# A change to a kernel

A Trainium2 kernel in Tile for eight cores. Each change is traced through the code before it is run; then its result is given, and at the end why.

## The inputs

The reference program's inputs, by name, type and shape, before any split over the cores:

~~~text
x: bfloat16 [1, 384, 384, 128]
L0_conv_norm_g: bfloat16 [128]
L0_conv_norm_b: bfloat16 [128]
L0_conv_Wl: bfloat16 [128, 128]
L0_conv_bl: bfloat16 [128]
L0_conv_Wlg: bfloat16 [128, 128]
L0_conv_blg: bfloat16 [128]
L0_conv_Wr: bfloat16 [128, 128]
L0_conv_br: bfloat16 [128]
L0_conv_Wrg: bfloat16 [128, 128]
L0_conv_brg: bfloat16 [128]
L0_conv_onorm_g: bfloat16 [128]
L0_conv_onorm_b: bfloat16 [128]
L0_conv_Wout: bfloat16 [128, 128]
L0_conv_bout: bfloat16 [128]
L0_conv_Wg: bfloat16 [128, 128]
L0_conv_bg: bfloat16 [128]
L1_conv_W_left: bfloat16 [128, 128]
L1_conv_b_left: bfloat16 [128]
L1_conv_W_right: bfloat16 [128, 128]
L1_conv_b_right: bfloat16 [128]
L1_conv_W_gate: bfloat16 [128, 128]
L1_conv_b_gate: bfloat16 [128]
L1_conv_W_eq: bfloat16 [128, 128]
L1_conv_b_eq: bfloat16 [128]
L1_conv_W_out: bfloat16 [128, 128]
L1_conv_b_out: bfloat16 [128]
L1_conv_ln_scale: bfloat16 [128]
L1_conv_ln_bias: bfloat16 [128]
~~~

## The kernel

This version passes the check below.

~~~python
import contextlib
from concourse import mybir
from concourse.kernels.custom_comms.operand import get_peer_info
from concourse.libnrt import PhysicalAddress, logical_to_physical_core_id
from concourse.masks import make_identity
BF = mybir.dt.bfloat16
F32 = mybir.dt.float32
I32 = mybir.dt.int32
ALU = mybir.AluOpType
ACT = mybir.ActivationFunctionType
GROUPS = [list(range(8))]
ENG = mybir.EngineType
ORDERED = {ENG.PE, ENG.Activation, ENG.DVE, ENG.Pool}
N = 384
C = 128
ROWS = 48
NB = 4
RB = 12
EPS = 1e-5
MAGIC = 0x5F3759DF
NZ = 6
def input_shard_spec():
    return {"x": (None, ("core_a", "core_b", "hbm"), None, None)}
def _pa(arm, rank):
    logical = arm.logical - arm.logical % 8 + rank
    return PhysicalAddress.from_phys(logical_to_physical_core_id(logical, arm.node_id_4), node_id=arm.node_id_4)
def _variance(E, pool, st, v, n, tag):
    d = pool.tile([128, n], F32, tag=tag + "d", name=tag + "d")
    m = pool.tile([128, n], F32, tag=tag + "m", name=tag + "m")
    return [
        lambda: E.tensor_tensor(d, st[:, :, 1], st[:, :, 4], ALU.subtract),
        lambda: E.scalar_tensor_tensor(m, st[:, :, 2], EPS * C, st[:, :, 5], ALU.add, ALU.add),
        lambda: E.scalar_tensor_tensor(d, d, 0.25, d, ALU.mult, ALU.mult),
        lambda: E.scalar_tensor_tensor(v, m, 1.0 / C, d, ALU.mult, ALU.add),
    ]
def _rsqrt(E, pool, v, rstd, n, tag):
    i = pool.tile([128, n], I32, tag=tag + "i", name=tag + "i")
    y = pool.tile([128, n], F32, tag=tag + "y", name=tag + "y")
    t = pool.tile([128, n], F32, tag=tag + "t", name=tag + "t")
    def newton(out):
        return [
            lambda: E.tensor_tensor(t, y, y, ALU.mult),
            lambda: E.scalar_tensor_tensor(t, t, -0.5, v, ALU.mult, ALU.mult),
            lambda: E.scalar_tensor_tensor(out, t, 1.5, y, ALU.add, ALU.mult),
        ]
    return [
        lambda: E.tensor_scalar(i, v.bitcast(I32), 1, None, ALU.logical_shift_right),
        lambda: E.tensor_scalar(y.bitcast(I32), i, -1, MAGIC, ALU.mult, ALU.add),
    ] + newton(y) + newton(rstd)
def _moments(E, pool, st, nm, rstd, n, tag):
    v = pool.tile([128, n], F32, tag=tag + "v", name=tag + "v")
    steps = _variance(E, pool, st, v, n, tag)
    return steps[:1] + [lambda: E.tensor_tensor(nm, st[:, :, 1], st[:, :, 4], ALU.add)] + steps[1:] + [
        lambda: E.tensor_scalar(nm, nm, -0.5, None, ALU.mult)] + _rsqrt(E, pool, v, rstd, n, tag)
def _weave(main, chain):
    main, chain = list(main), list(chain)
    n, done = len(main), 0
    for k, one in enumerate(main):
        one()
        upto = -(-len(chain) * (k + 1) // n)
        for step in chain[done:upto]:
            step()
        done = upto
    for step in chain[done:]:
        step()
class _Opened:
    def __init__(self, manager):
        self.manager = manager
        self.cc = manager.__enter__()
    def close(self):
        self.manager.__exit__(None, None, None)
def kernel(tc, ins, outs):
    nc = tc.nc
    x, out = ins["x"], outs[0]
    V, S, G, T = nc.vector, nc.scalar, nc.gpsimd, nc.tensor
    NP = ROWS // 2
    with contextlib.ExitStack() as es, contextlib.ExitStack() as es_p1:
        const = es.enter_context(tc.sbuf_pool(name="const", bufs=1))
        big = es.enter_context(tc.sbuf_pool(name="big", bufs=1))
        lrp = es.enter_context(tc.sbuf_pool(name="lrp", bufs=1))
        LB = 8 * 48 * RB * 2
        L = [lrp.tile([128, 8, 3, 16, RB], BF, name=f"L{b}", offset=b * LB) for b in range(NB)]
        Rr = big.tile([128, 48, 3, 8, NB, 4], BF, name="Rr")
        sx = const.tile([128, ROWS], F32, name="sx")
        p1 = es_p1.enter_context(tc.sbuf_pool(name="p1", bufs=2, reuse_waits="tile"))
        X = [p1.tile([128, 4, 3, 128], BF, name=f"X{k}", bufs=1) for k in range(ROWS // 4)]
        def xrow(r):
            return X[r // 4][:, r % 4]
        def load_x(k):
            nc.sync.dma_start(out=X[k].rearrange("p r s c -> p r (s c)"),
                              in_=x[0, 4 * k:4 * k + 4].rearrange("r (p s) c -> p r (s c)", s=3))
        load_x(0)
        ident = const.tile([128, 128], BF, name="ident")
        make_identity(nc, ident)
        ones = const.tile([128, 1], BF, name="ones")
        V.memset(ones, 1.0)
        Wcat = const.tile([128, 512], BF, name="Wcat")
        Wout = const.tile([128, 128], BF, name="Wout")
        Wg = const.tile([128, 128], BF, name="Wg")
        Wle = const.tile([128, 128], BF, name="Wle")
        Wgate = const.tile([128, 128], BF, name="Wgate")
        WrF = const.tile([128, 128], F32, name="WrF")
        WoC = const.tile([128, 128], BF, name="WoC")
        CC = const.tile([128, 128], BF, name="CC")
        lnsb = const.tile([128, 2, 128], BF, name="lnsb")
        vec = const.tile([128, 16], F32, name="vec")
        bo, bgx, ble, bgt, b384, bout1 = (vec[:, k:k + 1] for k in range(6))
        warm = const.tile([128, 1], BF, name="warm")
        S.activation(warm, ones, ACT.Sigmoid)
        groups = [(0, 2), (2, 4), (4, 8)] + [(8, 12)] + [(a, a + 6) for a in range(12, ROWS, 6)]
        gst = {}
        def group_of(r):
            return next(k for k, (a, e) in enumerate(groups) if a <= r < e)
        def stats_rows(rows):
            main, chain = [], []
            for r in rows:
                g = group_of(r)
                r0, r1 = groups[g]
                if g not in gst:
                    gst[g] = [p1.tile([128, 18] + k, F32, name=nme, bufs=4)
                              for nme, k in (("st", [6]), ("nm", []), ("rstd", []))]
                st, nm, rstd = gst[g]
                for s in range(3):
                    main.append(lambda o=st[:, (r - r0) * 3 + s], i=xrow(r)[:, s]: V.bn_stats(o, i))
                if r == r1 - 1:
                    nt = 3 * (r1 - r0)
                    chain += _moments(V, p1, st[:, 0:nt], nm[:, 0:nt], rstd[:, 0:nt], nt, f"a{nt}_")
            return main, chain
        for rows in (range(0, 2), range(2, 4)):
            main, chain = stats_rows(rows)
            if rows[0] == 0:
                _weave(main, [])
                first = chain
            else:
                _weave(main, first)
                first = chain
        with tc.sbuf_pool(name="prep", bufs=1) as pp, tc.psum_pool(name="prepp", bufs=1) as pps:
            vrow = pp.tile([2, 128], BF, name="vrow")
            raw = pp.tile([128, 4, 128], BF, name="raw")
            brow = pp.tile([1, 4, 128], BF, name="brow")
            for k, nme in enumerate(("norm_g", "norm_b")):
                nc.scalar.dma_start(out=vrow[k:k + 1, :], in_=ins["L0_conv_" + nme][None, :])
            for k, nme in enumerate(("Wl", "Wr", "Wlg", "Wrg")):
                (nc.sync if k % 2 else nc.scalar).dma_start(out=raw[:, k], in_=ins["L0_conv_" + nme][:, :])
            for k, nme in enumerate(("bl", "br", "blg", "brg")):
                (nc.sync if k % 2 else nc.scalar).dma_start(out=brow[:, k], in_=ins["L0_conv_" + nme][None, :])
            vps = pps.tile([128, 2], BF, name="vps")
            T.transpose(vps, vrow, ident[0:2, 0:2])
            vc = pp.tile([128, 2], F32, name="vc")
            V.tensor_copy(vc, vps)
            A0 = pp.tile([128, 128], BF, name="A0")
            G.affine_select(out=A0, in_=ident, pattern=[[0, 128]], compare_op=ALU.is_gt,
                            fill=-1.0, base=127, channel_multiplier=-1)
            M = pp.tile([128, 128], BF, name="M")
            V.tensor_scalar(M, A0, vc[:, 0:1], None, ALU.mult)
            V.tensor_copy(M[:, 127:128], vc[:, 1:2])
            e127 = pp.tile([1, 128], BF, name="e127")
            V.memset(e127, 0.0)
            V.memset(e127[:, 127:128], 1.0)
            wps = pps.tile([128, 512], F32, name="wps")
            T.matmul(wps, M, raw.rearrange("c g h -> c (g h)"), start=True, stop=False)
            T.matmul(wps, e127, brow.rearrange("c g h -> c (g h)"), start=False, stop=True)
            V.tensor_copy(Wcat, wps)
        for k in range(1, ROWS // 4):
            load_x(k)
        late = _late_loads(nc, p1, ins)
        with tc.psum_pool(name="ps1", bufs=2, reuse_waits="tile") as ps1:
            zbuf = [p1.tile([128, 6, 128], BF, name=f"z{k}", bufs=1) for k in range(NZ)]
            for zb in zbuf:
                G.memset(zb[:, :, 127:128], 1.0)
            def normalise(t):
                r = 2 * t
                g = group_of(r)
                st, nm, rstd = gst[g]
                z = zbuf[t % NZ]
                for k in range(6):
                    rr = r + k // 3
                    i = (rr - groups[g][0]) * 3 + k % 3
                    eng = V if t == 0 and k % 2 else G
                    eng.tensor_scalar(z[:, k, 0:127], xrow(rr)[:, k % 3, 0:127],
                                      nm[:, i:i + 1], rstd[:, i:i + 1], ALU.add, ALU.mult)
            zTs = {}
            def transpose(t):
                r = 2 * t
                z = zbuf[t % NZ]
                zfull = ps1.tile([128, 8, 128], BF, name="zps")
                zps = zfull[:, 0:6]
                sxp = zfull[:, 6:8].rearrange("p a b -> p (a b)").bitcast(F32)
                for k in range(6):
                    T.transpose(zps[:, k], z[:, k], ident)
                for k in range(6):
                    T.matmul(sxp[:, k // 3:k // 3 + 1], xrow(r + k // 3)[:, k % 3], ones,
                             start=(k % 3 == 0), stop=(k % 3 == 2))
                zTs[t] = p1.tile([128, 6, 128], BF, name="zT")
                S.copy(zTs[t], zps)
                S.copy(sx[:, r:r + 2], sxp[:, 0:2])
            def project(t, LRs):
                todo = []
                r = 2 * t
                def place(rr):
                    return (rr % RB % 3) * 4 + rr % RB // 3
                def gated(o, a, g):
                    V.tensor_tensor(o, a, g, ALU.mult)
                swap = place(r) > place(r + 1)
                p0, p1_ = sorted((place(r), place(r + 1)))
                for s in range(3):
                    pr = ps1.tile([128, 2, 512], F32, name="pr", bufs=3)
                    for q in range(2):
                        T.matmul(pr[:, q], zTs[t][:, 3 * (q ^ swap) + s], Wcat, start=True, stop=True)
                    sg = p1.tile([128, 2, 256], BF, name="sg", bufs=4)
                    S.activation(sg, pr[:, :, 256:512], ACT.Sigmoid)
                    lin = pr[:, :, 0:256]
                    if s == 2 or (s == 1 and t % 2):
                        lin = p1.tile([128, 2, 256], BF, name="lin", bufs=3)
                        S.copy(lin, pr[:, :, 0:256])
                    todo.append(lambda o=LRs[:, :, :, s, :, p0:p1_ + 1:p1_ - p0].rearrange("p l d h r -> p r (l d) h"),
                                a=lin.rearrange("p s (m h) -> p s m h", h=16),
                                g=sg.rearrange("p s (m h) -> p s m h", h=16): gated(o, a, g))
                return todo
            def announce(b):
                Rt = p1.tile([128, 8, 3, 16, RB], BF, name="Rt")
                return Rt, _Opened(tc.collective(replica_groups=GROUPS, shared_outs=[Rt, L[b]], sems=2))
            def exchange(b, LRs, opened):
                Rt, op = opened
                cc = op.cc
                inc = [cc.remote_dma_broadcast_einops(
                    dst.rearrange("p e s h r -> p e (s h r)"),
                    LRs[:, k].rearrange("p e s h r -> p e (s h r)"),
                    remote_sem=cc.sems[k], rearrange="R p S f -> S p R f")
                    for k, dst in ((1, Rt), (0, L[b]))]
                cc.wait_inc(cc.sems[1], inc[0], acquire=[Rt])
                cc.wait_inc(cc.sems[0], inc[1], acquire=[L[b]])
                op.close()
                return Rt
            def reorder(b, Rt):
                for sp, E in enumerate((G, V, S)):
                    (E.copy if E is S else E.tensor_copy)(
                        Rr[:, :, sp, :, b, :],
                        Rt[:, :, :, :, sp * 4:sp * 4 + 4].rearrange("p e s h u -> p (s h) e u"))
            LRs, Rts = {}, {}
            ahead, chain = 4, first
            with tc.manual_schedule(engines=ORDERED):
                normalise(0)
                for t in range(-2, NP):
                    if t >= 0 and t % 6 == 0:
                        LRs[t // 6] = p1.tile([128, 2, 8, 3, 16, RB], BF, name="LRs")
                    upto = min(ROWS, ahead + (4 if t < 1 else 2))
                    main, chain_next = stats_rows(range(ahead, upto))
                    ahead = upto
                    if t >= 0:
                        main += project(t, LRs[t // 6])
                    if 0 <= t + 1 < NP:
                        transpose(t + 1)
                    _weave(main, chain)
                    chain = chain_next
                    if 0 < t + 2 < NP:
                        normalise(t + 2)
                    if t >= 0 and t % 6 == 3:
                        opened = announce(t // 6)
                    if t >= 6 and t % 6 == 0:
                        Rts[t // 6 - 1] = exchange(t // 6 - 1, LRs[t // 6 - 1], opened)
                    if t >= 6 and t % 6 == 4:
                        reorder(t // 6 - 1, Rts[t // 6 - 1])
                Rts[NB - 1] = exchange(NB - 1, LRs[NB - 1], opened)
                _late_weights(nc, p1, ps1, late, ident, Wout, Wg, Wle, Wgate, WrF, WoC, CC, lnsb,
                              bo, bgx, ble, bgt, b384, bout1)
                reorder(NB - 1, Rts[NB - 1])
        es_p1.close()
        with tc.sbuf_pool(name="p2", bufs=2, reuse_waits="tile") as p2, \
                tc.psum_pool(name="ps2", bufs=1, reuse_waits="tile") as ps2:
            crs, css, stats, xrs, subs = {}, {}, {}, {}, {}
            P = [{} for _ in range(ROWS // 2)]
            def bank2():
                return ps2.tile([128, 2, 512], F32, name="mm", bufs=3)
            def einsum_group(b, i):
                if i == 0:
                    css[b] = p2.tile([128, 8, RB, 3, 16], BF, name="cs", bufs=1)
                sp, half = i // 2, i % 2
                ep = bank2()
                for hl in range(8):
                    h = half * 8 + hl
                    for s in range(3):
                        T.matmul(ep[:, hl // 4, hl % 4 * 96:hl % 4 * 96 + 96],
                                 Rr[:, s * 16 + h, sp].rearrange("p e b u -> p (e b u)"),
                                 L[b][:, :, s, h, :], start=(s == 0), stop=(s == 2))
                for c in range(2):
                    dst = css[b][:, :, :, sp, half * 8 + c * 4:half * 8 + c * 4 + 4].rearrange("p d r l -> p (d r) l")
                    src = ep[:, c, 0:384].rearrange("p (l f) -> p f l", l=4)
                    (V.tensor_copy if (b == 0 and c) else S.copy)(dst, src)
            def core_announce(b):
                crs[b] = p2.tile([128, 8, RB, 3, 16], BF, name="cr", bufs=3)
                return _Opened(tc.collective(replica_groups=GROUPS, shared_outs=[crs[b]], sems=1))
            def core_exchange(b, op):
                cs, cr, cc = css[b], crs[b], op.cc
                inc = cc.remote_dma_broadcast_einops(
                    cr.rearrange("p d r s h -> p d (r s h)"),
                    cs.rearrange("p d r s h -> p d (r s h)"),
                    remote_sem=cc.sems[0], rearrange="R p S f -> S p R f")
                cc.wait_inc(cc.sems[0], inc, acquire=[cr])
                op.close()
                stats[b] = (p2.tile([128, RB * 3, 6], F32, name="st2"),
                            p2.tile([128, RB * 3], F32, name="nm2"),
                            p2.tile([128, RB * 3], F32, name="rstd2"))
            dve, chains = [], []
            def core_stats(b, lo, hi):
                st, nm, rstd = stats[b]
                main = [lambda t=t: V.bn_stats(st[:, t], crs[b][:, :, t // 3, t % 3, :]) for t in range(lo, hi)]
                return main
            def core_moments(b, lo, hi):
                st, nm, rstd = stats[b]
                return _moments(V, p2, st[:, lo:hi], nm[:, lo:hi], rstd[:, lo:hi], hi - lo, "b")
            def where(t):
                k = t // 2
                return k // 3, k % 3, t % 2
            def load(k):
                b, sub = k // 3, k % 3
                xrs[k] = p2.tile([128, 4, 3, 128], BF, name="xr", bufs=3)
                i0 = RB * b + sub
                nc.sync.dma_start(out=xrs[k].rearrange("p r s c -> p r (s c)"),
                                  in_=x[0, i0:i0 + 10:3].rearrange("r (p s) c -> p r (s c)", s=3))
            def mm(W, rhs):
                ps = bank2()
                for q in range(2):
                    T.matmul(ps[:, q, 0:N], W, rhs[:, q], start=True, stop=True)
                return ps
            def stage_a(t):
                b, sub, rp = where(t)
                d = P[t]
                xps = ps2.tile([128, 2, 3, 128], BF, name="tp", bufs=2)
                for q in range(2):
                    for s in range(3):
                        T.transpose(xps[:, q, s], xrs[t // 2][:, rp * 2 + q, s], ident)
                d["xT"] = xT = p2.tile([128, 2, N], BF, name="xT", bufs=6)
                S.activation(xT, xps.rearrange("h q s p -> h q (s p)"), ACT.Identity, bias=bout1)
            def stage_g0(t):
                d = P[t]
                gp = mm(Wg, d["xT"])
                d["g"] = p2.tile([128, 2, N], BF, name="g_", bufs=5)
                S.activation(d["g"], gp[:, :, 0:N], ACT.Sigmoid, bias=bgx)
            def stage_n(t):
                b, sub, rp = where(t)
                st, nm, rstd = stats[b]
                P[t]["n"] = n_ = p2.tile([128, 2, 3, 128], BF, name="n_", bufs=3)
                for q in range(2):
                    pos = sub * 4 + rp * 2 + q
                    for s in range(3):
                        i = pos * 3 + s
                        G.tensor_scalar(n_[:, q, s].rearrange("p (e h) -> p e h", e=8), crs[b][:, :, pos, s, :],
                                        nm[:, i:i + 1], rstd[:, i:i + 1], ALU.add, ALU.mult)
            def stage_b(t):
                n_ = P[t]["n"]
                nps = ps2.tile([128, 2, 3, 128], BF, name="tp", bufs=2)
                for q in range(2):
                    for s in range(3):
                        T.transpose(nps[:, q, s], n_[:, q, s], ident)
                P[t]["nT"] = p2.tile([128, 2, N], BF, name="nT")
                S.copy(P[t]["nT"], nps.rearrange("h q s p -> h q (s p)"))
            def stage_c(t):
                d = P[t]
                zo = mm(Wout, d["nT"])
                d["sz"] = p2.tile([128, 2], F32, name="sz", bufs=3)
                d["zg"] = p2.tile([128, 2, N], BF, name="zg", bufs=7)
                for q in range(2):
                    dve.append(lambda q=q: V.scalar_tensor_tensor(
                        d["zg"][:, q], zo[:, q, 0:N], bo, d["g"][:, q], ALU.add, ALU.mult,
                        accum_out=d["sz"][:, q:q + 1]))
                d["x1"] = p2.tile([128, 2, N], BF, name="x1", bufs=7)
                dve.append(lambda: V.tensor_tensor(d["x1"], d["zg"], d["xT"], ALU.add))
            def stage_d(t):
                d = P[t]
                gt = mm(Wgate, d["x1"])
                gs = p2.tile([128, 2, N], BF, name="gs")
                S.activation(gs, gt[:, :, 0:N], ACT.Sigmoid, bias=bgt)
                le = mm(Wle, d["x1"])
                rsp = le[:, 1, N:N + 2]
                b, sub, rp = where(t)
                i0 = b * RB + sub + rp * 6
                T.matmul(rsp, WrF, sx[:, i0:i0 + 4:3], start=True, stop=False)
                T.matmul(rsp, WrF, d["sz"], start=False, stop=True)
                d["y"] = y = d["zg"]
                rs = p2.tile([128, 2], F32, name="rs")
                d["Wi"] = p2.tile([128, 2, 128], BF, name="Wi", bufs=5)
                dve.append(lambda: V.tensor_scalar(rs, rsp, b384, None, ALU.add))
                dve.append(lambda: V.scalar_tensor_tensor(y, le[:, :, 0:N], ble, gs, ALU.add, ALU.mult))
                for q in range(2):
                    dve.append(lambda q=q: V.tensor_scalar(d["Wi"][:, q], WoC, rs[:, q:q + 1], None, ALU.mult))
            def finals(t):
                d = P[t]
                fin = bank2()
                for q in range(2):
                    for s in range(3):
                        f = fin[:, q, s * 128:s * 128 + 128]
                        T.matmul(f, d["y"][:, q, s * 128:s * 128 + 128], d["Wi"][:, q], start=True, stop=False)
                        T.matmul(f, d["x1"][:, q, s * 128:s * 128 + 128], CC, start=False, stop=True)
                return fin
            def stage_e(t):
                k, rp = t // 2, t % 2
                if rp == 0:
                    subs[k] = (p2.tile([128, 6, 6], F32, name="st3"), p2.tile([128, 6], F32, name="sq"))
                st, sq = subs[k]
                fin = finals(t)
                for i in range(6):
                    f = fin[:, i // 3, i % 3 * 128:i % 3 * 128 + 128]
                    if rp == 0:
                        dve.append(lambda i=i, f=f: V.bn_stats(st[:, i], f))
                    else:
                        junk = p2.tile([128, 128], BF, name="junk")
                        S.activation(junk, f, ACT.Square, accum_out=sq[:, i:i + 1])
            def stage_f(k):
                st, sq = subs[k]
                v = p2.tile([128, 2, 6], F32, name="v3")
                rs3 = p2.tile([128, 12], F32, name="rs3")
                subs[k] = (rs3, p2.tile([128, 12, 128], BF, name="o", bufs=3))
                chains.extend(_variance(V, p2, st, v[:, 0], 6, "f"))
                chains.append(lambda: V.tensor_scalar(v[:, 1], sq, 1.0 / C, EPS, ALU.mult, ALU.add))
                chains.extend(_rsqrt(V, p2, v.rearrange("p a b -> p (a b)"), rs3, 12, "f"))
            def stage_g(t):
                rs3, o = subs[t // 2]
                rp = t % 2
                fin = finals(t)
                o = o[:, rp * 6:rp * 6 + 6]
                for q in range(2):
                    for s in range(3):
                        S.activation(o[:, q * 3 + s], fin[:, q, s * 128:s * 128 + 128], ACT.Copy,
                                     scale=rs3[:, rp * 6 + q * 3 + s:rp * 6 + q * 3 + s + 1])
            def stage_h(t):
                o = subs[t // 2][1][:, t % 2 * 6:t % 2 * 6 + 6]
                G.tensor_tensor(o, o, lnsb[:, 0:1].to_broadcast([128, 6, 128]), ALU.mult)
                G.tensor_tensor(o, o, lnsb[:, 1:2].to_broadcast([128, 6, 128]), ALU.add)
            def land_announce(k):
                if k % 2:
                    land = lrp.tile([128, 7, 4, N], BF, name=f"land{k}", offset=0)
                else:
                    land = p2.tile([128, 7, 4, N], BF, name="land", bufs=1)
                return land, _Opened(tc.collective(replica_groups=GROUPS, shared_outs=[land], sems=1, stream="land",
                                                   alternate_barrier_sems=True))
            def send(k, opened):
                o = subs[k][1].rearrange("p (r s) c -> p r (s c)", s=3)
                b, sub = k // 3, k % 3
                land, op = opened
                cc = op.cc
                def rows(r):
                    i0 = ROWS * r + RB * b + sub
                    return out[0, i0:i0 + 10:3].rearrange("u (p s) c -> p u (s c)", s=3)
                for arm in tc.SwitchCoreId([ENG.Pool, ENG.SP], n=128):
                    me = arm.logical % 8
                    if me == 0:
                        cc.wait_entry_barrier(synchronizes=[land])
                        total = sum(bin(get_peer_info(_pa(arm, r), arm.pa).peer_dma_mask).count("1")
                                    for r in range(1, 8))
                        cc.wait_inc(cc.sems[0], total, acquire=[land])
                        nc.sync.dma_start(out=rows(0), in_=o)
                        for r in range(1, 8):
                            nc.sync.dma_start(out=rows(r), in_=land[:, r - 1])
                    else:
                        peer = get_peer_info(arm.pa, _pa(arm, 0))
                        cc.remote_dma(land[:, me - 1], o, remote_sem=cc.sems[0],
                                      pid=peer.peer_pid, routing_id=peer.peer_routing_id,
                                      dma_engine_mask=peer.peer_dma_mask)
                op.close()
            LEAD = 4
            load(0)
            load(1)
            load(2)
            with tc.manual_schedule(engines=ORDERED):
                op = core_announce(0)
                for i in range(6):
                    einsum_group(0, i)
                core_exchange(0, op)
                op = core_announce(1)
                for t in range(LEAD):
                    stage_a(t)
                    if t:
                        stage_g0(t - 1)
                for i in range(6):
                    einsum_group(1, i)
                core_exchange(1, op)
                _weave(core_stats(0, 0, 12), [])
                _weave(core_stats(0, 12, 24), core_moments(0, 0, 12))
                stage_n(0)
                stage_n(1)
                dve.extend(core_stats(0, 24, 36))
                for t in range(NP + 9):
                    nb, i = t // 6 + 1, t % 6
                    if nb < NB and i < 4:
                        dve.extend(core_stats(nb, i * 9, i * 9 + 9))
                    if t < 2:
                        chains.extend(core_moments(0, t * 12 + 12, t * 12 + 24))
                    if nb < NB and i == 4:
                        chains.extend(core_moments(nb, 0, 36))
                    if t >= 8 and t % 2 == 0 and t // 2 - 4 < 12:
                        opened = land_announce((t - 8) // 2)
                    if 1 <= t < NP + 1:
                        stage_c(t - 1)
                    if 3 <= t < NP + 3:
                        stage_d(t - 3)
                    if t < NP:
                        stage_b(t)
                    if t + LEAD - 1 < NP:
                        stage_g0(t + LEAD - 1)
                    if t + LEAD < NP:
                        stage_a(t + LEAD)
                        if t % 2 == 1 and (t + LEAD) // 2 + 1 < 12:
                            load((t + LEAD) // 2 + 1)
                    if 7 <= t < NP + 7:
                        stage_g(t - 7)
                    if 4 <= t < NP + 4:
                        stage_e(t - 4)
                    if t >= 6 and t % 2 == 0 and t // 2 - 3 < 12:
                        stage_f(t // 2 - 3)
                    for i in range((t - 1) * 2, (t - 1) * 2 + 2):
                        if 0 <= i < 12:
                            einsum_group(2 + i // 6, i % 6)
                    _weave(dve, chains)
                    dve.clear()
                    chains.clear()
                    if t + 2 < NP:
                        stage_n(t + 2)
                    if 8 <= t < NP + 8:
                        stage_h(t - 8)
                    if t in (2, 5):
                        op = core_announce(t // 3 + 2)
                    if t in (4, 7):
                        core_exchange(t // 3 + 1, op)
                    if t >= 9 and t % 2 == 1:
                        send((t - 9) // 2, opened)
def _late_loads(nc, pp, ins):
    cols = ("L0_conv_onorm_g", "L0_conv_onorm_b", "L0_conv_bout", "L0_conv_bg", "L1_conv_b_left",
            "L1_conv_b_right", "L1_conv_b_gate", "L1_conv_b_eq", "L1_conv_b_out")
    vrow = pp.tile([9, 128], BF, name="vrow2", bufs=1)
    for k, nme in enumerate(cols):
        nc.sync.dma_start(out=vrow[k:k + 1, :], in_=ins[nme][None, :])
    w5 = pp.tile([128, 7, 128], BF, name="w5", bufs=1)
    for k, nme in enumerate(("L0_conv_Wout", "L0_conv_Wg", "L1_conv_W_left", "L1_conv_W_eq",
                             "L1_conv_W_gate", "L1_conv_W_out", "L1_conv_W_right")):
        nc.sync.dma_start(out=w5[:, k], in_=ins[nme][:, :])
    lnrow = pp.tile([1, 2, 128], BF, name="lnrow", bufs=1)
    nc.sync.dma_start(out=lnrow[:, 0], in_=ins["L1_conv_ln_scale"][None, :])
    nc.sync.dma_start(out=lnrow[:, 1], in_=ins["L1_conv_ln_bias"][None, :])
    return vrow, w5, lnrow
def _late_weights(nc, pp, pps, late, ident, Wout, Wg, Wle, Wgate, WrF, WoC, CC, lnsb,
                  bo, bgx, ble, bgt, b384, bout1):
    V, T = nc.vector, nc.tensor
    vrow, w5, lnrow = late
    psb = pps.tile([128, 8, 128], BF, name="zps").rearrange("p a b -> p (a b)")
    ps = psb.bitcast(F32)
    T.transpose(psb[:, 0:9], vrow, ident[0:9, 0:9])
    vb = pp.tile([128, 9], BF, name="vb")
    V.tensor_copy(vb, psb[:, 0:9])
    vc = pp.tile([128, 9], F32, name="vc2")
    V.tensor_copy(vc, vb)
    og, ob, bout0, bg0, bl1, br1, bgate1, beq1, bo1 = (vc[:, k:k + 1] for k in range(9))
    onesr = pp.tile([1, 128], BF, name="onesr")
    V.memset(onesr, 1.0)
    T.matmul(ps[:, 256:512], onesr, lnrow.rearrange("a b c -> a (b c)"), start=True, stop=True)
    V.tensor_copy(lnsb, ps[:, 256:512].rearrange("p (b c) -> p b c", b=2))
    V.tensor_scalar(Wout, w5[:, 0], og, None, ALU.mult)
    V.tensor_copy(Wg, w5[:, 1])
    V.tensor_tensor(Wle, w5[:, 2], w5[:, 3], ALU.add)
    V.tensor_copy(Wgate, w5[:, 4])
    V.tensor_copy(WrF, w5[:, 6])
    for k, (W, j) in enumerate(((w5[:, 0], 1), (Wg, 8), (Wle, 8), (Wgate, 8))):
        T.matmul(ps[:, 64 + k:65 + k], W, vb[:, j:j + 1], start=True, stop=True)
    V.tensor_tensor(bo, ps[:, 64:65], bout0, ALU.add)
    V.tensor_tensor(bgx, bg0, ps[:, 65:66], ALU.subtract)
    V.tensor_tensor(ble, bl1, beq1, ALU.add)
    V.tensor_tensor(ble, ble, ps[:, 66:67], ALU.subtract)
    V.tensor_tensor(bgt, bgate1, ps[:, 67:68], ALU.subtract)
    V.tensor_scalar(b384, br1, float(N), None, ALU.mult)
    V.tensor_copy(bout1, bo1)
    V.tensor_scalar(CC, ident, -1.0 / C, None, ALU.add)
    woT = pp.tile([128, 128], BF, name="woT")
    T.transpose(psb[:, 0:128], w5[:, 5], ident)
    V.tensor_copy(woT, psb[:, 0:128])
    T.matmul(ps[:, 128:256], woT, CC, start=True, stop=True)
    V.tensor_copy(WoC, ps[:, 128:256])
~~~

## The check

Each version is built for the chip and then run in the instruction-level simulator with its race detector on. The run must end, and the outputs must be finite and agree with the reference within bounds. A version can fail by a data race, a semaphore race, a deadlock, NaN or inf, wrong values, a read of memory that it has not written, or a refusal by the build. The simulator fills memory that was never written with NaN and refuses most reads of bytes that still belong to an earlier tile. Tile gives a tile its slot at its first write; tiles of one tag take their slots in the order in which the code first writes them, while other ready work may be reordered; a deadlock over slots is found when the kernel is built.

## Change 1, to the kernel above

~~~diff
--- before.py
+++ after.py
@@ -176,7 +176,7 @@
                 for k in range(6):
                     rr = r + k // 3
                     i = (rr - groups[g][0]) * 3 + k % 3
-                    eng = V if t == 0 and k % 2 else G
+                    eng = V if (t == 0 and k % 2) or (t > 18 and k % 3 == 2) else G
                     eng.tensor_scalar(z[:, k, 0:127], xrow(rr)[:, k % 3, 0:127],
                                       nm[:, i:i + 1], rstd[:, i:i + 1], ALU.add, ALU.mult)
             zTs = {}
@@ -210,7 +210,7 @@
                     sg = p1.tile([128, 2, 256], BF, name="sg", bufs=4)
                     S.activation(sg, pr[:, :, 256:512], ACT.Sigmoid)
                     lin = pr[:, :, 0:256]
-                    if s == 2 or (s == 1 and t % 2):
+                    if s and t < 17:
                         lin = p1.tile([128, 2, 256], BF, name="lin", bufs=3)
                         S.copy(lin, pr[:, :, 0:256])
                     todo.append(lambda o=LRs[:, :, :, s, :, p0:p1_ + 1:p1_ - p0].rearrange("p l d h r -> p r (l d) h"),
@@ -233,7 +233,7 @@
                 op.close()
                 return Rt
             def reorder(b, Rt):
-                for sp, E in enumerate((G, V, S)):
+                for sp, E in enumerate((G, V, S) if b < NB - 1 else (V, S, V)):
                     (E.copy if E is S else E.tensor_copy)(
                         Rr[:, :, sp, :, b, :],
                         Rt[:, :, :, :, sp * 4:sp * 4 + 4].rearrange("p e s h u -> p (s h) e u"))
@@ -270,11 +270,12 @@
                 tc.psum_pool(name="ps2", bufs=1, reuse_waits="tile") as ps2:
             crs, css, stats, xrs, subs = {}, {}, {}, {}, {}
             P = [{} for _ in range(ROWS // 2)]
+            dve, chains, late_dve = [], [], []
             def bank2():
                 return ps2.tile([128, 2, 512], F32, name="mm", bufs=3)
             def einsum_group(b, i):
                 if i == 0:
-                    css[b] = p2.tile([128, 8, RB, 3, 16], BF, name="cs", bufs=1)
+                    css[b] = p2.tile([128, 3, 8, RB, 16], BF, name="cs", bufs=1)
                 sp, half = i // 2, i % 2
                 ep = bank2()
                 for hl in range(8):
@@ -284,27 +285,37 @@
                                  Rr[:, s * 16 + h, sp].rearrange("p e b u -> p (e b u)"),
                                  L[b][:, :, s, h, :], start=(s == 0), stop=(s == 2))
                 for c in range(2):
-                    dst = css[b][:, :, :, sp, half * 8 + c * 4:half * 8 + c * 4 + 4].rearrange("p d r l -> p (d r) l")
+                    dst = css[b][:, sp, :, :, half * 8 + c * 4:half * 8 + c * 4 + 4].rearrange("p d r l -> p (d r) l")
                     src = ep[:, c, 0:384].rearrange("p (l f) -> p f l", l=4)
-                    (V.tensor_copy if (b == 0 and c) else S.copy)(dst, src)
+                    if c and b >= 2:
+                        late_dve.append(lambda dst=dst, src=src: V.tensor_copy(dst, src))
+                    else:
+                        (V.tensor_copy if c and b == 0 else S.copy)(dst, src)
             def core_announce(b):
-                crs[b] = p2.tile([128, 8, RB, 3, 16], BF, name="cr", bufs=3)
-                return _Opened(tc.collective(replica_groups=GROUPS, shared_outs=[crs[b]], sems=1))
-            def core_exchange(b, op):
-                cs, cr, cc = css[b], crs[b], op.cc
-                inc = cc.remote_dma_broadcast_einops(
-                    cr.rearrange("p d r s h -> p d (r s h)"),
-                    cs.rearrange("p d r s h -> p d (r s h)"),
-                    remote_sem=cc.sems[0], rearrange="R p S f -> S p R f")
-                cc.wait_inc(cc.sems[0], inc, acquire=[cr])
-                op.close()
+                crs[b] = p2.tile([128, 3, 8, RB, 16], BF, name="cr", bufs=3)
                 stats[b] = (p2.tile([128, RB * 3, 6], F32, name="st2"),
                             p2.tile([128, RB * 3], F32, name="nm2"),
                             p2.tile([128, RB * 3], F32, name="rstd2"))
-            dve, chains = [], []
+                return _Opened(tc.collective(replica_groups=GROUPS, shared_outs=[crs[b]], sems=1 if b else 3))
+            def core_exchange(b, op, sp=None):
+                cs, cr, cc = css[b], crs[b], op.cc
+                if sp is None:
+                    inc = cc.remote_dma_broadcast_einops(
+                        cr.rearrange("p s d r h -> p s d (r h)"), cs.rearrange("p s d r h -> p s d (r h)"),
+                        remote_sem=cc.sems[0], rearrange="R p s S f -> S p s R f")
+                    cc.wait_inc(cc.sems[0], inc, acquire=[cr])
+                    op.close()
+                    return
+                op.incs = getattr(op, "incs", []) + [cc.remote_dma_broadcast_einops(
+                    cr[:, sp].rearrange("p d r h -> p d (r h)"), cs[:, sp].rearrange("p d r h -> p d (r h)"),
+                    remote_sem=cc.sems[sp], rearrange="R p S f -> S p R f")]
+                if sp == 2:
+                    for k in range(3):
+                        cc.wait_inc(cc.sems[k], op.incs[k], acquire=[cr[:, k]])
+                    op.close()
             def core_stats(b, lo, hi):
                 st, nm, rstd = stats[b]
-                main = [lambda t=t: V.bn_stats(st[:, t], crs[b][:, :, t // 3, t % 3, :]) for t in range(lo, hi)]
+                main = [lambda t=t: V.bn_stats(st[:, t], crs[b][:, t % 3, :, t // 3, :]) for t in range(lo, hi)]
                 return main
             def core_moments(b, lo, hi):
                 st, nm, rstd = stats[b]
@@ -345,7 +356,7 @@
                     pos = sub * 4 + rp * 2 + q
                     for s in range(3):
                         i = pos * 3 + s
-                        G.tensor_scalar(n_[:, q, s].rearrange("p (e h) -> p e h", e=8), crs[b][:, :, pos, s, :],
+                        G.tensor_scalar(n_[:, q, s].rearrange("p (e h) -> p e h", e=8), crs[b][:, s, :, pos, :],
                                         nm[:, i:i + 1], rstd[:, i:i + 1], ALU.add, ALU.mult)
             def stage_b(t):
                 n_ = P[t]["n"]
@@ -423,9 +434,15 @@
                     for s in range(3):
                         S.activation(o[:, q * 3 + s], fin[:, q, s * 128:s * 128 + 128], ACT.Copy,
                                      scale=rs3[:, rp * 6 + q * 3 + s:rp * 6 + q * 3 + s + 1])
+            def tiles_of(t):
+                return subs[t // 2][1][:, t % 2 * 6:t % 2 * 6 + 6]
+            def stage_scale(t):
+                dve.append(lambda: V.tensor_tensor(tiles_of(t), tiles_of(t),
+                                                   lnsb[:, 0:1].to_broadcast([128, 6, 128]), ALU.mult))
             def stage_h(t):
-                o = subs[t // 2][1][:, t % 2 * 6:t % 2 * 6 + 6]
-                G.tensor_tensor(o, o, lnsb[:, 0:1].to_broadcast([128, 6, 128]), ALU.mult)
+                o = tiles_of(t)
+                if t % 2:
+                    G.tensor_tensor(o, o, lnsb[:, 0:1].to_broadcast([128, 6, 128]), ALU.mult)
                 G.tensor_tensor(o, o, lnsb[:, 1:2].to_broadcast([128, 6, 128]), ALU.add)
             def land_announce(k):
                 if k % 2:
@@ -466,7 +483,8 @@
                 op = core_announce(0)
                 for i in range(6):
                     einsum_group(0, i)
-                core_exchange(0, op)
+                    if i % 2:
+                        core_exchange(0, op, i // 2)
                 op = core_announce(1)
                 for t in range(LEAD):
                     stage_a(t)
@@ -480,7 +498,7 @@
                 stage_n(0)
                 stage_n(1)
                 dve.extend(core_stats(0, 24, 36))
-                for t in range(NP + 9):
+                for t in range(NP + 7):
                     nb, i = t // 6 + 1, t % 6
                     if nb < NB and i < 4:
                         dve.extend(core_stats(nb, i * 9, i * 9 + 9))
@@ -488,12 +506,12 @@
                         chains.extend(core_moments(0, t * 12 + 12, t * 12 + 24))
                     if nb < NB and i == 4:
                         chains.extend(core_moments(nb, 0, 36))
-                    if t >= 8 and t % 2 == 0 and t // 2 - 4 < 12:
-                        opened = land_announce((t - 8) // 2)
+                    if 7 <= t < NP + 7 and t % 2:
+                        stage_scale(t - 7)
                     if 1 <= t < NP + 1:
                         stage_c(t - 1)
-                    if 3 <= t < NP + 3:
-                        stage_d(t - 3)
+                    if 2 <= t < NP + 2:
+                        stage_d(t - 2)
                     if t < NP:
                         stage_b(t)
                     if t + LEAD - 1 < NP:
@@ -502,28 +520,31 @@
                         stage_a(t + LEAD)
                         if t % 2 == 1 and (t + LEAD) // 2 + 1 < 12:
                             load((t + LEAD) // 2 + 1)
-                    if 7 <= t < NP + 7:
-                        stage_g(t - 7)
-                    if 4 <= t < NP + 4:
-                        stage_e(t - 4)
-                    if t >= 6 and t % 2 == 0 and t // 2 - 3 < 12:
-                        stage_f(t // 2 - 3)
+                    if 6 <= t < NP + 6:
+                        stage_g(t - 6)
+                    if 3 <= t < NP + 3:
+                        stage_e(t - 3)
+                    if t >= 5 and t % 2 == 1 and (t - 5) // 2 < 12:
+                        stage_f((t - 5) // 2)
                     for i in range((t - 1) * 2, (t - 1) * 2 + 2):
                         if 0 <= i < 12:
                             einsum_group(2 + i // 6, i % 6)
                     _weave(dve, chains)
-                    dve.clear()
+                    dve[:] = late_dve
+                    late_dve.clear()
                     chains.clear()
                     if t + 2 < NP:
                         stage_n(t + 2)
-                    if 8 <= t < NP + 8:
-                        stage_h(t - 8)
+                    if 7 <= t < NP + 7:
+                        stage_h(t - 7)
                     if t in (2, 5):
                         op = core_announce(t // 3 + 2)
                     if t in (4, 7):
                         core_exchange(t // 3 + 1, op)
-                    if t >= 9 and t % 2 == 1:
-                        send((t - 9) // 2, opened)
+                    if t >= 8 and t % 2 == 0:
+                        send((t - 8) // 2, opened)
+                    if t >= 7 and t % 2 == 1 and (t - 7) // 2 < 12:
+                        opened = land_announce((t - 7) // 2)
 def _late_loads(nc, pp, ins):
     cols = ("L0_conv_onorm_g", "L0_conv_onorm_b", "L0_conv_bout", "L0_conv_bg", "L1_conv_b_left",
             "L1_conv_b_right", "L1_conv_b_gate", "L1_conv_b_eq", "L1_conv_b_out")
~~~

### Trace

1. Inventory, in diff order.
 - `normalise`: k=2 and k=5 move from G to V for t=19..23 (writes `zbuf[t%6]`).
 - `project`: `lin` copies for s=1,2 when t<17, none after (tag `lin`, 3 slots; `pr`, 3×2 banks).
 - `reorder`: last batch uses V, S, V.
 - `cs`/`cr` become `[128, 3, 8, RB, 16]`; for b>=2 the c=1 copies go to `late_dve`.
 - `core_announce` now makes `stats[b]`; 3 sems for b=0. `core_exchange` may send one `sp` at a time.
 - `core_stats` and `stage_n` are re-indexed.
 - `stage_scale` is new on V for even tiles; `stage_h` multiplies only odd ones.
 - Loop is NP+7=31 trips; stages d, e, f, g, h, send and announce shift.

2. `normalise` on V. `normalise(19)` is called in trip 17 after the weave, reading rows 38 and 39, group (36,42). Are its moments ready? `ahead` after trip t is 16+2t, so row 41 enters in trip 13 and its chain runs in trip 14. `zbuf[1]` was last transposed for tile 13 in trip 12. Column 127 keeps the 1.0 from `G.memset`. Operands are SBUF with fp32 `[P,1]` scalars, which VectorE takes. Closed.

3. `lin`. At t=0 two tiles are written, at t=1 a third and a fourth; the fourth needs the gate of t=0, which V runs in trip 0's weave and which waits only on S of trip 0. At t=17 all three gates read `pr[:, :, 0:256]`: one PSUM input beside SBUF `sg`. Could S and V read that bank at once, a collision in the Trainium skill's PSUM page? Each V gate needs `sg`, the output of the S read, so it comes after. `project(18)` needs the three `pr` slots, released by gates in weave 17; nothing in that V order waits on T of trip 18. No cycle.

4. `reorder` (V, S, V): same APs, disjoint `sp` slices, SBUF to SBUF. `Rt` is acquired in `exchange` beforehand. Legal.

5. Layout. `dst = css[b][:, sp, :, :, h0:h0+4]`: d steps 12*16=192, r steps 16, so (d r) merges with step 16, count 96, matching `src` f=96. `core_stats` reads `[:, t%3, :, t//3, :]`: s=t%3, pos=t//3; `stage_n` uses i=pos*3+s and `[:, s, :, pos, :]`. These agree; bn_stats still sees 8×16=128 values.

6. Split exchange for b=0. After i=1, 3, 5 the slices sp=0, 1, 2 are complete (`half` 0 and 1, both c copies issued immediately on S or V). Each send reads `cs[:, sp]` and lands in `cr[:, sp]` on its own `sems[sp]`; can one wait be met by another increment? `wait_inc(cc.sems[k], op.incs[k], ...)` pairs them one to one. The three acquires cover all of `cr`, and `op.close()` follows before `core_announce(1)`. For b>=1 the pattern is `"R p s S f -> S p s R f"`, with S and R both 8 and s kept: shapes match. The helper's body and its handling of a partial acquire are left out of the printed lines.

7. Deferred copies. Trip 3 makes (2,4),(2,5); their c=1 copies reach V first in weave 4, because `dve[:] = late_dve` precedes later extends. `core_exchange(2)` comes after weave 4, so cs is whole. For b=3: trip 6, copied in weave 7, exchanged after weave 7. Nothing is left over.

8. Do held `ep` tiles deadlock tag `mm` (3 slots)? Trip 4 on T after ep, ep of trip 3: zo, gt, le, gp, fin, ep, ep. gt and le take the slots of trip 3's two ep tiles, so they wait for V's late copies. Those are first in weave 4 and need only T and S of trip 3. gp waits for V's zo reads, and fin for S's sigmoid on gt. The first ep waits for V's le reads. No V item in weave 4 needs an ep of trip 4. Closed.

9. `cs` has one slot. `einsum_group(3, 0)` in trip 4 has S write `css[3]` while `css[2]` still awaits V's late copies and the send. Is there a loop? S stalls there; the send sits after `stage_n(6)` on Pool, which needs the moments in weave 4. Weave 4 needs S's gs sigmoid, which is earlier in S's queue than the stalled copy; `stage_e(1)` has rp=1 and runs on S, also earlier. So V, then Pool, then the send proceed, and S resumes. No cycle.

10. Shifted stages. `stage_d(j)` in trip j+2 reads x1 and sz from weave j+1. `stage_e(j)` in j+3 reads y and Wi from weave j+2. `stage_f(k)` in 2k+5 reads bn_stats of weave 2k+3 and `sq` of trip 2k+4; `stage_e(2k+2)` in the same trip uses `subs[k+1]`. `stage_g(2k)` in 2k+6 reads rs3 of weave 2k+5. Last: `stage_e(23)` trip 26, `stage_f(11)` 27, `stage_g(23)` 29.

11. Slots. Wi has 5: Wi(t-2) takes the place of Wi(t-7), last read by `stage_g` in trip t-1. zg and x1 have 7: tile t-1 replaces t-8, last read in t-2. rs3 has 2: k+2 is written in weave 2k+9, k last read in 2k+7. o has 3: o(k+3) starts in 2k+12, send(k) is in 2k+8.

12. `stage_scale(2k)` enters `dve` in trip 2k+7, after S wrote that half in 2k+6; `stage_h(2k)` adds on G after the weave. `stage_h(2k+1)` in 2k+8 does both. Each tile gets one multiply and one add. `tiles_of` is evaluated after `stage_f` replaced `subs[k]`.

13. Sends. `send(k)` is in trip 2k+8 after `stage_h(2k+1)`; `land_announce(k)` ends trip 2k+7. At trip 7 `core_exchange(3)` closes first, then announce(0). send(0) in trip 8 precedes announce(1) in 9, so no land collective overlaps another. Odd `land` is 7*4*384*2=21504 bytes over L[0..2]; the last einsum is trip 6, announce(1) trip 9. send(11) is trip 30, the last. Barrier internals are not printed.

14. `stats[b]` made early: slots come at first write. `stats[2]` is first written in weave 6, and `stats[0]` is last read by `stage_n(5)` in trip 3. Sound.

15. Weighing: no fault found in the printed lines. The riskiest new access is V's late write of `css[2]` in weave 4 beside the one-slot `cs`; it is closed by `dve[:] = late_dve` placing it ahead of `core_exchange(2)`, with S's stalled copy behind everything V needs. What remains is the unprinted broadcast helper with an extra axis and partial acquires. The forecast is a pass.

Verdict before the run: it passes the check (chance of passing: 82 in 100).

### Result

The version passed the check.

## Why change 1 passed

A near version deadlocked:

~~~text
concourse.bass_interp.DeadlockException: Deadlock detected!
Tile xr_3694 (needed by I-3695, InstDMACopy from kernel.py::320) is waiting for a slot of tag 'xr' (without tag= or offset=, a tile's tag is its name) of pool 'p2' (bufs=3); all of that tag's slots are held by xr_2548, xr_2850, xr_3171.
Tile mm_2565 (needed by I-2566, InstMatmult from kernel.py::283) is waiting for a slot of tag 'mm' (without tag= or offset=, a tile's tag is its name) of pool 'ps2' (bufs=3); all of that tag's slots are held by mm_2507, mm_2518, mm_2552.
If the tiles on a line above must be live at the same time, raise bufs= for their tag or give some of them another tag.
[cut]
~~~

From that version to this one (the hunks that bear on the fault; 4 others are left out):

~~~diff
--- before.py
+++ after.py
@@ -271,4 +271,5 @@
             crs, css, stats, xrs, subs = {}, {}, {}, {}, {}
             P = [{} for _ in range(ROWS // 2)]
+            dve, chains, late_dve = [], [], []
             def bank2():
                 return ps2.tile([128, 2, 512], F32, name="mm", bufs=3)
@@ -287,5 +288,8 @@
                     dst = css[b][:, sp, :, :, half * 8 + c * 4:half * 8 + c * 4 + 4].rearrange("p d r l -> p (d r) l")
                     src = ep[:, c, 0:384].rearrange("p (l f) -> p f l", l=4)
-                    (V.tensor_copy if c and b != 1 else S.copy)(dst, src)
+                    if c and b >= 2:
+                        late_dve.append(lambda dst=dst, src=src: V.tensor_copy(dst, src))
+                    else:
+                        (V.tensor_copy if c and b == 0 else S.copy)(dst, src)
             def core_announce(b):
                 crs[b] = p2.tile([128, 3, 8, RB, 16], BF, name="cr", bufs=3)
@@ -522,5 +531,6 @@
                             einsum_group(2 + i // 6, i % 6)
                     _weave(dve, chains)
-                    dve.clear()
+                    dve[:] = late_dve
+                    late_dve.clear()
                     chains.clear()
                     if t + 2 < NP:
~~~

The riskiest place is the in-loop `einsum_group`. In the near version its `V.tensor_copy` is issued before `_weave(dve, chains)`, while earlier `mm` tiles wait for readers still queued in `dve`.

The near version used `(V.tensor_copy if c and b != 1 else S.copy)(dst, src)`. In trip 3 the tiles `zo`, `le` and `fin` (`stage_e(0)`, `rp == 0`, hence `V.bn_stats`) hold all three `mm` slots. The next `ep` needs a slot. V's copy of that `ep` stands before the reads that would free one, so the two wait on each other.

The message fits. `mm_2565` waits behind `mm_2507`, `mm_2518` and `mm_2552`, and the 12 matmuls of `finals` fill 2553 to 2564 between `mm_2552` and `mm_2565`. The message does not name which tile is which, but `kernel.py::283` is the matmul of `einsum_group`, and tiles and instructions counted in the code's order give the same spacing: 11 from `zo` to `le`, and 34 from `le` to the `fin` of `stage_e` with `rp == 0`. The `xr` line is likely a later load stalled behind it.

Here `late_dve.append(...)` and `dve[:] = late_dve` put the copy at the head of the next trip's weave, so weave 3 needs no `ep` of trip 3. The kernel before the change used `S.copy` for b>=2.

The rule comes from the code and the message: a V instruction must not precede in V's order the reads that free the slot its own input needs.

On a chip. No chip run of this version is shown, and a pass in the simulator leaves that open.

The trace in hindsight. Step 8 decided it: "No V item in weave 4 needs an ep of trip 4." The same property saves trip 3. Step 8 tested only trip 4, where `stage_e(1)` is read on S; it left out trips 3 and 5, where `fin` also waits for V. Its slot assignments ("gp waits for V's zo reads") are an assumed allocation, and the message speaks against that one: in the near run `zo` still holds its slot after `gp` and then `fin` have been given theirs, so `gp` need not wait for `zo`. The verdict does not depend on them. Step 15 ranked `cs` above this risk.

Nothing else in the trace is false. Recounts of `ahead`, 21504 bytes, the trips and the slot distances agree.

Steps 6 and 13 rested on unprinted helper and barrier lines. For the simulator, the pass settles the extra-axis broadcast and the partial acquires.

To carry over. When PSUM evacuations move to an engine whose other work is deferred into a list, check in each trip whether the direct copy precedes, in that engine's order, the reads that free the slot its input needs. Count the trips where every slot is held by deferred readers.
